# A change to a kernel

A Trainium2 kernel in Tile. Each change is traced through the code before it is run; then its result is given, and at the end why.

## The inputs

The reference program's inputs, by name, type and shape:

~~~text
L0_attn_x: float32 [4, 512, 256]
L0_attn_wq: float32 [2048, 256]
L0_attn_wk: float32 [512, 256]
L0_attn_wv: float32 [512, 256]
L0_attn_wo: float32 [256, 2048]
L0_attn_key_weights: float32 [16]
L0_ffn_router_w: float32 [256, 8]
L0_ffn_router_b: float32 [8]
L0_ffn_expert_w: float32 [8, 256, 256]
L0_ffn_expert_b: float32 [8, 256]
L0_ffn_proj_w: float32 [256, 256]
L0_ffn_proj_b: float32 [256]
L0_ffn_norm_w: float32 [256]
~~~

## The kernel

This version passes the check below. Parts that the changes do not touch are left out, as marked.

~~~python
import math
from contextlib import ExitStack
import concourse.bass as bass
import concourse.tile as tile
from concourse import mybir
from concourse.masks import make_causal_mask, make_identity, make_upper_triangular
from concourse._compat import with_exitstack
F32 = mybir.dt.float32
I32 = mybir.dt.int32
AF = mybir.ActivationFunctionType
ALU = mybir.AluOpType
AX = mybir.AxisListType
P = 128
B = 4
S = 512
D = 256
H = 16
KV = 4
G = H // KV
HD = 128
E = 8
NC = D // P
NT = S // P
HALF = HD // 2
BL = 32
NB = P // BL
PARTS = ((0, 1), (2,), (3,))
GB = 2
NK = GB * NT
SLOTS = 2 * NK + E - 1
PAIRS = (SLOTS + 1) // 2
LN_EPS = 1e-5
RMS_EPS = 1e-6
LOWEST = -3.0e38
def macaron_kernel(outer: tile.TileContext, *args):
    outer.close()
    outer.compile()
    with tile.TileContext(outer.nc, schedule_with_timeline_sim=True) as tc:
        macaron(tc, *args)
@with_exitstack
def macaron(ctx: ExitStack, tc: tile.TileContext, x, wq, wk, wv, wo, key_weights, router_w, router_b,
                   expert_w, expert_b, proj_w, proj_b, norm_w, cos, sin, ramp, out):
    nc = tc.nc
    const = ctx.enter_context(tc.tile_pool(name="const", bufs=1))
    work = ctx.enter_context(tc.tile_pool(name="work", bufs=2))
    small = ctx.enter_context(tc.tile_pool(name="small", bufs=3))
    psum = ctx.enter_context(tc.tile_pool(name="psum", bufs=2, space=bass.MemoryType.PSUM))
    dram = ctx.enter_context(tc.tile_pool(name="dram", bufs=1, space=bass.MemoryType.DRAM))
    xs = [const.tile([P, NT, D], F32, tag=f"x{b}", name=f"x{b}") for b in range(B)]
    rw = const.tile([P, NC, E], F32, tag="rw", name="rw")
    rb = const.tile([P, E], F32, tag="rb", name="rb")
    rmp = const.tile([P, E], F32, tag="rmp", name="rmp")
    pw = const.tile([P, NC, D], F32, tag="pw", name="pw")
    pb = const.tile([P, D], F32, tag="pb", name="pb")
    nw = const.tile([P, D], F32, tag="nw", name="nw")
    wq_sb = const.tile([P, NC, H * HD], F32, tag="wq", name="wq_sb")
    wk_sb = const.tile([P, NC, KV * HD], F32, tag="wk", name="wk_sb")
    wv_sb = const.tile([P, NC, KV * HD], F32, tag="wv", name="wv_sb")
    wo_sb = const.tile([P, H, D], F32, tag="wo", name="wo_sb")
    kws = const.tile([P, H], F32, tag="kws", name="kws")
    cos_sb = const.tile([P, S], F32, tag="cos", name="cos_sb")
    sin_sb = const.tile([P, S], F32, tag="sin", name="sin_sb")
    def load_x(b):
        nc.sync.dma_start(xs[b], x[b * S : (b + 1) * S, :].rearrange("(t p) d -> p t d", p=P))
    nc.sync.dma_start(xs[0][:, 0, :], x[:P, :])
# ... lines 66 to 68 left out
    places = [
        const.tile([P, NB, sum(t + 1 for t in ts), G * BL], F32, tag=f"turned{i}", name=f"turned{i}")
        for i, ts in enumerate(PARTS)
    ]
    def experts(who):
# ... lines 74 to 78 left out
        eb = work.tile([P, E, D], F32, tag="prT", name=f"eb_{who}")
# ... lines 80 to 94 left out
    def experts_late():
        ews = wq_sb.rearrange("p c n -> p (c n)").rearrange("p (j e c f) -> p j e c f", j=E // 2, e=2, c=NC)
        ebs = [a.rearrange("p c n -> p (c n)").rearrange("p (e f) -> p e f", f=D) for a in (wv_sb, wk_sb)]
        dense[1] = [ews[:, j] for j in range(E // 2)], [a[:, i : i + 2, :] for a in ebs for i in (0, 2)]
        for j in range(E // 2):
            e = 2 * j
            nc.sync.dma_start(
                ews[:, j].rearrange("p e c f -> p (e c) f"),
                expert_w[e : e + 2].rearrange("e (c p) f -> p (e c) f", p=P),
            )
            if j % 2 == 0:
                nc.sync.dma_start(
                    ebs[j // 2].rearrange("p e f -> p (e f)"),
                    expert_b[2 * j : 2 * j + 4, :].rearrange("e f -> (e f)").partition_broadcast(P),
                )
            yield
    dense = {0: experts(0)}
    nc.scalar.dma_start(pw, proj_w.rearrange("(c p) f -> p c f", p=P))
    nc.scalar.dma_start(pb, proj_b.partition_broadcast(P))
    nc.scalar.dma_start(nw, norm_w.partition_broadcast(P))
    nc.sync.dma_start(wk_sb, wk.rearrange("(c p) n -> p c n", p=P))
    nc.sync.dma_start(wv_sb, wv.rearrange("(c p) n -> p c n", p=P))
    nc.sync.dma_start(cos_sb, cos)
    nc.sync.dma_start(sin_sb, sin)
    nc.sync.dma_start(kws, key_weights.partition_broadcast(P))
    nc.sync.dma_start(wq_sb, wq.rearrange("(c p) n -> p c n", p=P))
    for b in range(2, B):
        load_x(b)
    nc.sync.dma_start(wo_sb, wo)
    wb = dram.tile([E, P, NC + 1, D], F32, tag="wb", name="wb")
    for i in range(E // 2):
        nc.sync.dma_start(
            wb[2 * i : 2 * i + 2, :, :NC, :].rearrange("e p c f -> p e (c f)"),
            dense[0][0][i].rearrange("p e c f -> p e (c f)"),
        )
    for j in range(E // 2):
        nc.sync.dma_start(wb[2 * j : 2 * j + 2, :, NC, :].rearrange("e p f -> p e f"), dense[0][1][j])
    ident = const.tile([P, P], F32, tag="ident", name="ident")
    make_identity(nc, ident)
    mask = const.tile([P, S], F32, tag="mask", name="mask")
    nc.gpsimd.memset(mask[:, : S - BL], 0.0)
    for a in range(NB):
        make_causal_mask(nc, mask[a * BL : (a + 1) * BL, S - BL :], mask_val=LOWEST)
    mhalf = const.tile([P, NT], F32, tag="mhalf", name="mhalf")
    nc.gpsimd.memset(mhalf, -0.5)
    before = const.tile([P, P], F32, tag="before", name="before")
    make_upper_triangular(nc, before, val=1.0, diag=False)
    ones = const.tile([P, P], F32, tag="ones", name="ones")
    nc.gpsimd.memset(ones, 1.0)
    tri = const.tile([P, E, E], F32, tag="tri", name="tri")
    nc.gpsimd.memset(tri, 1.0)
    nc.gpsimd.affine_select(
        out=tri, in_=tri, compare_op=ALU.is_gt, fill=0.0, base=0, pattern=[[1, E], [-1, E]], channel_multiplier=0
    )
    count = const.tile([P, P], F32, tag="count", name="count")
    nc.gpsimd.iota(count, pattern=[[1, P]], base=0, channel_multiplier=0, allow_small_or_imprecise_dtypes=True)
    tens = const.tile([P, NK], F32, tag="tens", name="tens")
    nc.gpsimd.iota(tens, pattern=[[P, NK]], base=0, channel_multiplier=0, allow_small_or_imprecise_dtypes=True)
    token = const.tile([P, NK], F32, tag="token", name="token")
    nc.gpsimd.iota(token, pattern=[[P, NK]], base=0, channel_multiplier=1, allow_small_or_imprecise_dtypes=True)
    nc.gpsimd.tensor_scalar_mul(nw, nw, 0.5)
    nc.gpsimd.tensor_scalar_mul(kws, kws, 1.0 / math.sqrt(HD))
    def layernorm(b, xn, who, ts=range(NT)):
        some = slice(ts[0], ts[-1] + 1)
        mv = small.tile([P, NT, 2], F32, tag="mv", name=f"mv_{who}")
        rstd = small.tile([P, NT], F32, tag="rstd", name=f"rstd_{who}")
        for t in ts:
            st = small.tile([P, nc.vector.BN_STATS_DIM], F32, tag="st", name=f"st_{who}_{t}")
            nc.vector.bn_stats(st, xs[b][:, t, :])
            nc.vector.bn_aggr(mv[:, t, :], st)
        nc.gpsimd.tensor_scalar_add(rstd[:, some], mv[:, some, 1], LN_EPS)
        nc.gpsimd.tensor_tensor(rstd[:, some], rstd[:, some], mhalf[:, some], ALU.pow)
        yield
        for t in ts:
            nc.vector.tensor_scalar(
                xn[:, t, :], xs[b][:, t, :], mv[:, t, 0:1], rstd[:, t : t + 1], ALU.subtract, ALU.mult
            )
        yield
    def transposed(xn, xnT, who, ts=range(NT), dense=False):
        some = slice(ts[0] * P, (ts[-1] + 1) * P)
        for c in range(NC):
            pt = psum.tile([P, S], F32, tag="pt", name=f"ptx_{who}_{c}")
            for t in ts:
                nc.tensor.transpose(pt[:, t * P : (t + 1) * P], xn[:, t, c * P : (c + 1) * P], ident)
            if c == 1 and dense:
                nc.vector.tensor_copy(xnT[c][:, some], pt[:, some])
            else:
                nc.scalar.copy(xnT[c][:, some], pt[:, some])
    def ffn_route(f, b, group=None, ts=range(NT), half=False):
        who = f"f{f}_{b}_{ts[0]}"
        n, some = len(ts), slice(ts[0], ts[-1] + 1)
        k = NT * (b - group.first) if group else 0
        if group:
            xn = work.tile([P, NT, D], F32, tag="xf", name=f"xn_{who}", bufs=1)
            xnT = [work.tile([P, 2, NC, P], F32, tag="xT", name=f"xnT_{who}_{c}") for c in range(NC)]
            xnT = [a.rearrange("p a c q -> p (a c q)") for a in xnT]
        else:
            if ts[0] == 0:
                both = work.tile([P, 2, NT * D], F32, tag="v", name=f"xn_{who}")
# ... lines 194 to 203 left out
        pl = psum.tile([P, NT, E], F32, tag="pj", name=f"pl_{who}")
# ... lines 205 to 210 left out
        def st8(tag, bufs=1):
            return small.tile([P, NT, E], F32, tag=tag, name=f"{tag}_{who}", bufs=bufs)[:, :n, :]
        def st1(tag):
            return small.tile([P, NT], F32, tag=tag, name=f"{tag}_{who}", bufs=1)[:, :n]
        def wide(a):
            return a.unsqueeze(2).to_broadcast([P, n, E])
        ramp_b = rmp.unsqueeze(1).to_broadcast([P, n, E])
        def pick(values, i):
            top, last = st1(f"top{i}"), st1(f"last{i}")
            hit = group.hits[:, i - 1, k : k + NT, :] if group else st8(f"hit{i}")
            nc.vector.tensor_reduce(top, values, AX.X, ALU.max)
            nc.vector.tensor_tensor(hit, values, wide(top), ALU.is_equal)
            nc.vector.tensor_tensor(hit, hit, ramp_b, ALU.mult)
            nc.vector.tensor_reduce(last, hit, AX.X, ALU.max)
            nc.vector.tensor_tensor(hit, hit, wide(last), ALU.is_equal)
            return top, hit
        lg, rest = st8("lg"), st8("rest")
        nc.vector.tensor_tensor(lg, pl[:, some, :], rb.unsqueeze(1).to_broadcast([P, n, E]), ALU.add)
        top1, hit1 = pick(lg, 1)
        nc.vector.scalar_tensor_tensor(rest, hit1, LOWEST, lg, ALU.mult, ALU.add)
        top2, hit2 = pick(rest, 2)
        e2, w1 = st1("e2"), st1("w1")
        nc.vector.tensor_tensor(e2, top2, top1, ALU.subtract)
        if group:
            nc.scalar.activation(e2, e2, AF.Exp)
        else:
            nc.scalar.activation(e2, e2, AF.Tanh, scale=0.5)
        for t in ts:
            nc.gpsimd.tensor_tensor(xn[:, t, :], xn[:, t, :], pb, ALU.add)
        yield
        if group:
            nc.vector.tensor_scalar_add(w1, e2, 1.0)
            nc.vector.reciprocal(w1, w1)
            nc.vector.tensor_scalar_mul(group.w[:, 0, k : k + NT], w1, 0.5)
            nc.vector.tensor_tensor(group.w[:, 1, k : k + NT], e2, group.w[:, 0, k : k + NT], ALU.mult)
            nc.vector.tensor_tensor(group.both[:, k : k + NT, :], hit1, hit2, ALU.add)
            for i in range(k, k + NT):
                nc.gpsimd.tensor_tensor(group.above[:, i + 1, :], group.above[:, i, :], group.both[:, i, :], ALU.add)
            nc.gpsimd.dma_start(group.res[rows, :].rearrange("(t p) d -> p t d", p=P), xn)
            return
        fw = st8("fw", 3)
        part = 0.25 if half else 0.5
        nc.vector.tensor_scalar(w1, e2, -part, part, ALU.mult, ALU.add)
        nc.vector.tensor_scalar(e2, e2, part, part, ALU.mult, ALU.add)
        nc.vector.tensor_tensor(hit1, hit1, wide(w1), ALU.mult)
        nc.vector.tensor_tensor(hit2, hit2, wide(e2), ALU.mult)
        nc.vector.tensor_tensor(fw, hit1, hit2, ALU.add)
        for i, t in enumerate(ts):
            fws[t] = fw[:, i, :]
    summed = []
    def sum_on_tensor(f, b, t, fw, acc):
        dg = work.tile([P, 4, P], F32, tag="pr", name="dg", bufs=5)
        for i, (_, e) in enumerate(summed):
            nc.gpsimd.tensor_scalar_mul(dg[:, i, :], ident, fw[:, e : e + 1])
        accT = work.tile([P, NC, P], F32, tag="accT", name=f"accT_{f}_{b}_{t}", bufs=1)
        pts = [psum.tile([P, P], F32, tag="pt", name=f"ptc_{f}_{b}_{t}_{c}") for c in range(NC)]
        terms = [(acc, ident)] + [(s, dg[:, i, :]) for i, (s, _) in enumerate(summed)]
        for i, (s, d) in enumerate(terms):
            for c in range(NC):
# ... lines 270 to 275 left out
    def ffn_experts(f, b, t, routed, weights, pairs=range(E // 2), acc=None):
        _, xnT, fws = routed
        ews, ebs = weights
        who = f"f{f}_{b}_{t}"
        first = acc is None
        if first:
            acc = work.tile([P, 2, D], F32, tag="ga", name=f"acc_{who}")[:, 0, :]
        for j in pairs:
            ph = psum.tile([P, 2, D], F32, tag="sc", name=f"ph_{who}_{j}", bufs=3)
            for c in range(NC):
                nc.tensor.matmul(
                    ph, xnT[c][:, t * P : (t + 1) * P], ews[j][:, :, c, :],
                    start=(c == 0), stop=(c == NC - 1),
                )
            h = work.tile([P, 2, D], F32, tag="h", name=f"h_{who}_{j}")
            nc.vector.tensor_tensor(h, ph, ebs[j], ALU.add)
            s = work.tile([P, 2, D], F32, tag="tb", name=f"s_{who}_{j}", bufs=3)
            nc.scalar.activation(s, h, AF.Silu)
            for i in range(2):
                e = 2 * j + i
                if f == 1 and t == NT - 1 and e >= E - 4:
                    summed.append((s[:, i, :], e))
                    continue
                if first and e == 2 * pairs[0]:
                    nc.vector.tensor_scalar_mul(acc, s[:, i, :], fws[t][:, e : e + 1])
                else:
                    nc.vector.scalar_tensor_tensor(acc, s[:, i, :], fws[t][:, e : e + 1], acc, ALU.mult, ALU.add)
        return acc
    def ffn_behind(f, b, weights):
        xn, xnT, fws = dense_routed[f, b]
        ews, ebs = weights
        for t in range(NT):
            acc = work.tile([P, 2, D], F32, tag="ga", name=f"acc_{f}_{b}_{t}")[:, 0, :]
            for j in range(E // 2):
                who = f"f{f}_{b}_{t}_{j}"
                ph = psum.tile([P, 2, D], F32, tag="pt", name=f"ph_{who}")
                for c in range(NC):
                    nc.tensor.matmul(
                        ph, xnT[c][:, t * P : (t + 1) * P], ews[j][:, :, c, :],
                        start=(c == 0), stop=(c == NC - 1),
                    )
                h = work.tile([P, 2, D], F32, tag="h", name=f"h_{who}")
                nc.vector.tensor_tensor(h, ph, ebs[j], ALU.add)
                s = work.tile([P, 2, D], F32, tag="tb", name=f"s_{who}", bufs=3)
                nc.scalar.activation(s, h, AF.Tanh, scale=0.5)
                yield
                nc.vector.scalar_tensor_tensor(h, s, 1.0, h, ALU.add, ALU.mult)
                for i in range(2):
                    e = 2 * j + i
                    if e == 0:
                        nc.vector.tensor_scalar_mul(acc, h[:, i, :], fws[t][:, 0:1])
                    else:
                        nc.vector.scalar_tensor_tensor(
                            acc, h[:, i, :], fws[t][:, e : e + 1], acc, ALU.mult, ALU.add
                        )
            running.append(ffn_finish(f, b, t, xn[:, t, :], acc))
    class Group:
        def __init__(self, f, first):
            self.f, self.first = f, first
            self.xn = dram.tile([NK * P, D], F32, tag=f"xn{f}", name=f"xn_dram{f}")
            self.res = dram.tile([NK * P, D], F32, tag=f"res{f}", name=f"res{f}")
            self.rows = dram.tile([SLOTS * P, D], F32, tag=f"rows{f}", name=f"rows{f}")
            def kept(shape, n, dtype=F32):
                return small.tile(shape, dtype, tag=n, name=f"{n}_{f}", bufs=1)
            self.hits = kept([P, 2, NK, E], "hits")
            self.both = kept([P, NK, E], "both")
            self.above = kept([P, NK + 1, E], "above")
            self.w = kept([P, 2, NK], "w")
            self.slot = kept([P, 2, NK], "slot", I32)
            self.source = kept([P, SLOTS], "source", I32)
            self.expert = kept([1, SLOTS], "expert", I32)
            nc.gpsimd.memset(self.above[:, 0, :], 0.0)
    def ffn_slots(g):
        f = g.f
        def tmp(shape, n, dtype=F32):
            return small.tile(shape, dtype, tag=n, name=f"{n}_{f}", bufs=1)
        def wide(shape, n):
            return work.tile(shape, F32, tag="pr", name=f"{n}_{f}", bufs=5)
        rank = psum.tile([P, NK + 1, E], F32, tag="pj", name=f"rank_{f}")
        nc.tensor.matmul(rank[:, :NK, :], ones, g.above[:, :NK, :], start=True, stop=False)
        nc.tensor.matmul(rank[:, :NK, :], before, g.both, start=False, stop=True)
        nc.tensor.matmul(rank[:, NK, :], ones, g.above[:, NK, :], start=True, stop=True)
        yield
        more = wide([P, E, NK], "more")
        nc.vector.tensor_tensor(
            more, rank[:, NK, :].unsqueeze(2).to_broadcast([P, E, NK]),
            tens.unsqueeze(1).to_broadcast([P, E, NK]), ALU.is_gt,
        )
        tiles, base = tmp([P, E], "tiles"), tmp([P, E], "base")
        nc.vector.tensor_reduce(tiles, more, AX.X, ALU.add)
        sums = wide([P, E, E], "lower")
        nc.vector.tensor_tensor(sums, tiles.unsqueeze(1).to_broadcast([P, E, E]), tri, ALU.mult)
        nc.vector.tensor_reduce(base, sums, AX.X, ALU.add)
        pos = wide([P, NK, E], "pos")
        nc.vector.scalar_tensor_tensor(
            pos, base.unsqueeze(1).to_broadcast([P, NK, E]), float(P), rank[:, :NK, :], ALU.mult, ALU.add
        )
        sel = wide([P, 2, NK, E], "sel")
        for i in range(2):
            nc.vector.tensor_tensor(sel[:, i], g.hits[:, i], pos, ALU.mult)
        slot = tmp([P, 2, NK], "slotf")
        nc.vector.tensor_reduce(slot, sel, AX.X, ALU.add)
        nc.vector.tensor_copy(g.slot, slot)
        yield
        upto = wide([P, SLOTS, E], "upto")[0:1]
        nc.vector.tensor_tensor(
            upto, base[0:1, :].unsqueeze(1).to_broadcast([1, SLOTS, E]),
            count[0:1, :SLOTS].unsqueeze(2).to_broadcast([1, SLOTS, E]), ALU.is_le,
        )
        number = tmp([P, SLOTS], "number")[0:1]
        nc.vector.tensor_reduce(number, upto, AX.X, ALU.add)
        nc.vector.tensor_scalar_add(g.expert, number, -1.0)
        tile_i, place_i = tmp([P, 2, NK], "tilei", I32), tmp([P, 2, NK], "placei", I32)
        nc.vector.tensor_single_scalar(tile_i, g.slot, 7, ALU.logical_shift_right)
        nc.vector.tensor_single_scalar(place_i, g.slot, P - 1, ALU.bitwise_and)
        tile_f, place_f = tmp([P, 2, NK], "tilef"), tmp([P, 2, NK], "placef")
        nc.vector.tensor_copy(tile_f, tile_i)
        nc.vector.tensor_copy(place_f, place_i)
        yield
        source = psum.tile([P, SLOTS], F32, tag="pt", name=f"source_{f}")
        for i in range(2):
            inn = work.tile([P, NK, SLOTS], F32, tag="h", name=f"inn_{f}_{i}")
            nc.vector.tensor_tensor(
                inn, count[:, :SLOTS].unsqueeze(1).to_broadcast([P, NK, SLOTS]),
                tile_f[:, i, :].unsqueeze(2).to_broadcast([P, NK, SLOTS]), ALU.is_equal,
            )
            nc.vector.tensor_tensor(inn, inn, token.unsqueeze(2).to_broadcast([P, NK, SLOTS]), ALU.mult)
            for j in range(GB):
                at = work.tile([P, NT, P], F32, tag="pr", name=f"at_{f}_{i}_{j}", bufs=5)
                nc.vector.tensor_tensor(
                    at, count.unsqueeze(1).to_broadcast([P, NT, P]),
                    place_f[:, i, j * NT : (j + 1) * NT].unsqueeze(2).to_broadcast([P, NT, P]), ALU.is_equal,
                )
                for t in range(NT):
                    k = j * NT + t
                    nc.tensor.matmul(
                        source, at[:, t, :], inn[:, k, :], start=(i == 0 and k == 0), stop=(i == 1 and k == NK - 1)
                    )
                yield
        nc.vector.tensor_copy(g.source, source)
    def slots_pair(g, p):
        n = min(2, SLOTS - 2 * p)
        who = f"{g.f}_{p}"
        wts = []
        xg = work.tile([P, 2, D], F32, tag="xg", name=f"xg_{who}")
        for m in range(n):
            i = 2 * p + m
            e = nc.sync.value_load(g.expert[0:1, i : i + 1], min_val=0, max_val=E - 1)
            wt = work.tile([P, 1, NC + 1, D], F32, tag="wt", name=f"wt_{who}_{m}", bufs=4)
            nc.sync.dma_start(wt, wb[bass.DynSlice(e, 1)].rearrange("e p c f -> p e c f"))
            wts.append(wt)
            nc.gpsimd.indirect_dma_start(
                xg[:, m, :], None, g.xn[:, :], bass.IndirectOffsetOnAxis(ap=g.source[:, i : i + 1], axis=0)
            )
        yield
        yield
        pt = psum.tile([P, 2, NC, P], F32, tag="pt", name=f"ptg_{who}")
        for m in range(n):
            for c in range(NC):
                nc.tensor.transpose(pt[:, m, c, :], xg[:, m, c * P : (c + 1) * P], ident)
        xT = work.tile([P, 2, NC, P], F32, tag="xT", name=f"xT_{who}", bufs=2)
        nc.scalar.copy(xT[:, :n], pt[:, :n])
        yield
        ph = psum.tile([P, 2, D], F32, tag="pt", name=f"phg_{who}")
        h = work.tile([P, 2, D], F32, tag="h", name=f"hg_{who}")
        for m in range(n):
            for c in range(NC):
                nc.tensor.matmul(ph[:, m, :], xT[:, m, c, :], wts[m][:, 0, c, :], start=(c == 0), stop=(c == NC - 1))
        for m in range(n):
            nc.vector.tensor_tensor(h[:, m, :], ph[:, m, :], wts[m][:, 0, NC, :], ALU.add)
        s = work.tile([P, 2, D], F32, tag="tb", name=f"sg_{who}", bufs=3)
        nc.scalar.activation(s[:, :n], h[:, :n], AF.Tanh, scale=0.5)
        yield
        nc.vector.scalar_tensor_tensor(h[:, :n], s[:, :n], 1.0, h[:, :n], ALU.add, ALU.mult)
        yield
        nc.sync.dma_start(g.rows[2 * p * P : (2 * p + n) * P, :].rearrange("(m p) d -> p m d", p=P), h[:, :n])
    def combine(g, k):
        who = f"{g.f}_{k}"
        ga = work.tile([P, 2, D], F32, tag="ga", name=f"ga_{who}")
# ... lines 455 to 461 left out
        acc = ga[:, 0, :]
        nc.vector.tensor_scalar_mul(acc, acc, g.w[:, 0, k : k + 1])
        nc.vector.scalar_tensor_tensor(acc, ga[:, 1, :], g.w[:, 1, k : k + 1], acc, ALU.mult, ALU.add)
        res = work.tile([P, D], F32, tag="res", name=f"res_{who}")
# ... lines 466 to 468 left out
    def ffn_finish(f, b, t, y, acc, last=False):
        who = f"f{f}_{b}_{t}"
        pt = psum.tile([P, NC, P], F32, tag="pt", name=f"ptc_{who}")
        for c in range(NC):
            nc.tensor.transpose(pt[:, c, :], acc[:, c * P : (c + 1) * P], ident)
        accT = work.tile([P, NC, P], F32, tag="accT", name=f"accT_{who}", bufs=1)
        nc.scalar.copy(accT, pt)
        yield
        yield from ffn_out(f, b, t, y, accT, last)
    def ffn_out(f, b, t, y, accT, last):
        who = f"f{f}_{b}_{t}"
        po = psum.tile([P, D], F32, tag="pj", name=f"po_{who}")
        for c in range(NC):
            nc.tensor.matmul(po, accT[:, c, :], pw[:, c, :], start=(c == 0), stop=(c == NC - 1))
        nc.vector.tensor_tensor(y, po, y, ALU.add)
        yield
        sq = work.tile([P, 2 * D], F32, tag="h", name=f"sq_{who}")[:, :D]
        ms = small.tile([P, 1], F32, tag="ms", name=f"ms_{who}")
        nc.scalar.activation(sq, y, AF.Square, accum_out=ms)
        nc.gpsimd.tensor_scalar(ms, ms, 1.0 / D, RMS_EPS, ALU.mult, ALU.add)
        nc.gpsimd.tensor_tensor(ms, ms, mhalf[:, 0:1], ALU.pow)
        yield
        nc.vector.scalar_tensor_tensor(y, y, ms, nw, ALU.mult, ALU.mult)
        (nc.vector if last else nc.gpsimd).tensor_tensor(xs[b][:, t, :], xs[b][:, t, :], y, ALU.add)
        if f == 1:
            r = b * S + t * P
            queue = nc.gpsimd if b < GB else nc.sync
            queue.dma_start(out[r : r + P, :], xs[b][:, t, :])
    def rope(dst, ps, who, scale=None):
        def blocks(a):
            return a.rearrange("p (k q) -> p k q", q=BL)
        tb = work.tile([P, S], F32, tag="tb", name=f"tb_{who}", bufs=3)
        lo, hi = slice(0, HALF), slice(HALF, HD)
        for o, i in ((lo, hi), (hi, lo)):
            if scale is None:
                nc.scalar.copy(tb[o, :], ps[i, :])
            else:
                nc.scalar.mul(tb[o, :], ps[i, :], scale[i, :])
        if scale is None:
            nc.vector.tensor_tensor(dst, blocks(ps), blocks(cos_sb), ALU.mult)
        else:
            nc.vector.scalar_tensor_tensor(dst, blocks(ps), scale, blocks(cos_sb), ALU.mult, ALU.mult)
        nc.vector.tensor_tensor(tb, tb, sin_sb, ALU.mult)
        nc.gpsimd.tensor_tensor(dst, dst, blocks(tb), ALU.subtract)
    def attn_prepare(b):
        who = f"a{b}"
        xn = work.tile([P, NT, D], F32, tag="xf", name=f"xn_{who}", bufs=1)
        yield from layernorm(b, xn, who)
        xnT = work.tile([P, NC, S], F32, tag="xnT", name=f"xnT_{who}")
        transposed(xn, [xnT[:, c, :] for c in range(NC)], who)
        yield
        v = work.tile([P, NT, KV * HD], F32, tag="v", name=f"v_{who}")
        for t in range(NT):
            pv = psum.tile([P, KV * HD], F32, tag="pj", name=f"pv_{who}_{t}")
            for c in range(NC):
                nc.tensor.matmul(
                    pv, xnT[:, c, t * P : (t + 1) * P], wv_sb[:, c, :], start=(c == 0), stop=(c == NC - 1)
                )
            nc.scalar.copy(v[:, t, :], pv)
            if t == 1:
                yield
        prep[b] = xnT, v
    def projected(xnT, w, h, who):
        ps = psum.tile([P, S], F32, tag="pj", name=f"pp_{who}")
        for c in range(NC):
            nc.tensor.matmul(
                ps, w[:, c, h * HD : (h + 1) * HD], xnT[:, c, :], start=(c == 0), stop=(c == NC - 1)
            )
        return ps
    def attn_k(b, kv, prep):
        kT = work.tile([P, S], F32, tag="kT", name=f"kT_{b}_{kv}")
        rope(kT.rearrange("p (k q) -> p k q", q=BL), projected(prep[0], wk_sb, kv, f"k_{b}_{kv}"), f"k_{b}_{kv}")
        return kT
    def attn_q(b, h, prep, qT):
        rope(qT[:, :, h % G, :], projected(prep[0], wq_sb, h, f"q_{b}_{h}"), f"q_{b}_{h}", kws[:, h : h + 1])
    def attn_scores(ts, part, qT, kT, who):
        turned = places[part]
        runs = sum(t + 1 for t in ts)
        first = 0
        for t in ts:
            nm = small.tile([P, NB], F32, tag="nm", name=f"nm_{who}_{t}")
            sums = small.tile([P, NB], F32, tag="sums", name=f"sums_{who}_{t}")
            prs = []
            for r in range(NB):
                n = (NB * t + r + 1) * BL
                ps = psum.tile([P, S], F32, tag="sc", name=f"ps_{who}_{t}_{r}", bufs=3)
                nc.tensor.matmul(ps[:, :n], qT[:, NB * t + r, :, :], kT[:, :n], start=True, stop=True)
                nc.vector.tensor_tensor_reduce(
                    out=ps[:, :n], in0=ps[:, :n], in1=mask[:, S - n :], scale=-1.0, scalar=-LOWEST,
                    op0=ALU.add, op1=ALU.min, accum_out=nm[:, r : r + 1],
                )
                pr = work.tile([P, S], F32, tag="pr", name=f"pr_{who}_{t}_{r}", bufs=5)
                nc.scalar.activation(
                    pr[:, :n], ps[:, :n], AF.Exp, bias=nm[:, r : r + 1], scale=-1.0, accum_out=sums[:, r : r + 1]
                )
                prs.append((n, pr))
            nc.vector.reciprocal(sums, sums)
            for r, (n, pr) in enumerate(prs):
                nc.scalar.mul(pr[:, :n], pr[:, :n], sums[:, r : r + 1])
                whole = n // P
                if whole:
                    nc.vector.transpose(
                        turned[:, :, first : first + whole, r * BL : (r + 1) * BL].rearrange("p c j q -> p j c q"),
                        pr[:, : whole * P].rearrange("p (j c i) -> p j c i", c=NB, i=BL),
                    )
                if whole * P < n:
                    nc.vector.transpose(
                        turned[:, : r + 1, first + t, r * BL : (r + 1) * BL],
                        pr[:, whole * P : n].rearrange("p (c i) -> p c i", i=BL),
                    )
            first += t + 1
        prT = work.tile([P, NB, NT * G * BL], F32, tag="prT", name=f"prT_{who}")
        for g in range(NB):
            for c in range(NB):
                nc.sync.dma_start(
                    prT[c * BL : (c + 1) * BL, g, : runs * P],
                    turned[g * BL : (g + 1) * BL, c, :, :].rearrange("p j x -> p (j x)"),
                )
        return prT
    def attn_values(b, kv, ts, prT, v):
        oTs = []
        first = 0
        for t in ts:
            who = f"{b}_{kv}_{t}"
            po = psum.tile([P, G, P], F32, tag="po", name=f"pa_{who}", bufs=1)
# ... lines 594 to 599 left out
            oT = work.tile([P, G, P], F32, tag="oT", name=f"oT_{who}")
# ... lines 601 to 603 left out
    def attn_out(b, kv, t, oT):
        pw_ = psum.tile([P, D], F32, tag="pt", name=f"pw_{b}_{kv}_{t}")
        for i in range(G):
            nc.tensor.matmul(
                pw_, oT[:, i, :], wo_sb[:, kv * G + i, :], start=(i == 0), stop=(i == G - 1)
            )
        nc.vector.tensor_tensor(xs[b][:, t, :], pw_, xs[b][:, t, :], ALU.add)
    def at_once(steps):
        for _ in steps:
            pass
    def ffn_dense(f, b, weights, ahead=None):
        routed = dense_routed.pop((f, b))
        late = None
        for t in range(NT):
            acc = ffn_experts(f, b, t, routed, weights)
            if late is not None:
                at_once(ffn_finish(f, b, t - 1, routed[0][:, t - 1, :], late))
            late = acc
            if t == 1 and ahead is not None:
                at_once(ahead)
        y = routed[0][:, NT - 1, :]
        if f == 1:
            at_once(ffn_out(f, b, NT - 1, y, sum_on_tensor(f, b, NT - 1, routed[2][NT - 1], late), True))
        else:
            at_once(ffn_finish(f, b, NT - 1, y, late))
    NU = KV * len(PARTS)
# ... lines 630 to 632 left out
    def project(g, heads):
        if g >= len(groups):
            return
        b, kv = groups[g]
        for i in heads:
            if i == 0:
                kTs[g] = attn_k(b, kv, prep[b])
                qTs[g] = work.tile([P, S // BL, G, BL], F32, tag="qT", name=f"qT_{b}_{kv}")
            attn_q(b, kv * G + i, prep[b], qTs[g])
    prTs = {}
    def score(n):
        if n < len(units):
            g, ts = units[n]
            who = "_".join(str(i) for i in (*groups[g], ts[0]))
            prTs[n] = attn_scores(ts, PARTS.index(ts), qTs[g], kTs[g], who)
    dense_routed = {}
    at_once(ffn_route(0, 0, ts=(0,)))
    at_once(ffn_route(0, 0, ts=(1, 2, 3)))
    ffn_dense(0, 0, dense[0], ffn_route(0, 1))
    routed = dense_routed.pop((0, 1))
    def experts_of(t, pairs=range(E // 2), acc=None):
        return ffn_experts(0, 1, t, routed, dense[0], pairs, acc)
    def finish(t, acc):
        at_once(ffn_finish(0, 1, t, routed[0][:, t, :], acc))
    def zeros(part):
        first = 0
        for t in PARTS[part]:
            for c in range(1, NB):
                nc.gpsimd.memset(places[part][:, c, first + t, : c * BL], 0.0)
            first += t + 1
    acc0 = experts_of(0)
    acc1 = experts_of(1)
    finish(0, acc0)
    at_once(attn_prepare(0))
    acc2 = experts_of(2, (2, 3))
    finish(1, acc1)
    acc3 = experts_of(3, (2, 3))
    project(0, (0,))
    acc2 = experts_of(2, (0,), acc2)
    project(0, (1,))
    acc3 = experts_of(3, (0,), acc3)
    project(0, (2,))
    acc2 = experts_of(2, (1,), acc2)
    project(0, (3,))
    acc3 = experts_of(3, (1,), acc3)
    zeros(0)
    score(0)
    finish(2, acc2)
    project(1, (0,))
    finish(3, acc3)
    project(1, (1,))
    zeros(1)
    zeros(2)
    score(1)
    PLACES = 4
    begin = {}
    def at(place, steps):
        begin.setdefault(place, []).append(steps)
    def routed_ffn(f, first, routes, slots):
        def route(b):
            if f not in gs:
                gs[f] = Group(f, first)
            yield from ffn_route(f, b, gs[f])
        def later(steps, *args):
            yield from steps(gs[f], *args)
        for b, place in zip((first, first + 1), routes):
            at(place, route(b))
        at(slots, later(ffn_slots))
        place = slots + 8
        for p in range(PAIRS):
            at(place + 2 * p, later(slots_pair, p))
        place += 2 * PAIRS + 5
        for k in range(NK):
            at(place + 3 * k, later(combine, k))
    def behind(f, b):
        yield from ffn_behind(f, b, dense[f])
    gs = {}
    L = PLACES * NU
    routed_ffn(0, 2, (0, 4), 10)
    routed_ffn(1, 0, (L + 20, 2 * L + 6), 2 * L + 14)
    for b in range(1, B):
        at(b * L - 28, attn_prepare(b))
    at(3 * L + 14, ffn_route(1, 2, half=True))
    at(43 * PLACES, experts_late())
    at(3 * L + 30, behind(1, 2))
    at(187, ffn_route(1, 3, ts=(0, 1)))
    at(187 + PLACES, ffn_route(1, 3, ts=(2,)))
    running = []
    def place(i):
        running.extend(begin.get(i, ()))
        for steps in list(running):
            if next(steps, "done") == "done":
                running.remove(steps)
    waiting = []
    for n, (g, ts) in enumerate(units):
        b, kv = groups[g]
        place(PLACES * n)
        part = PARTS.index(ts)
        project(g + (1 if part == 0 else 2), ((2, 3), (0,), (1,))[part])
        place(PLACES * n + 1)
        score(n + 2)
        place(PLACES * n + 2)
        for w in waiting:
            attn_out(*w)
        place(PLACES * n + 3)
        waiting = attn_values(b, kv, ts, prTs.pop(n), prep[b][1])
    for w in waiting:
        attn_out(*w)
    last = ffn_route(1, B - 1, ts=(3,))
    while running:
        next(last, None)
        place(None)
    ffn_dense(1, B - 1, dense[1], last)
def kernel(**inputs):
    import numpy as np
    import concourse.bacc as bacc
    from concourse.bass_utils import run_bass_kernel_spmd
    def given(name):
        return np.asarray(inputs["L0_" + name])
    def rows(a):
        return np.ascontiguousarray(a.T)
    inv_freq = np.float32(1.0) / np.power(np.float32(10000.0), np.arange(HALF, dtype=np.float32) / np.float32(HALF))
# ... lines 755 to 775 left out
    args = [
        nc.dram_tensor(f"in_{name}_dram", a.shape, mybir.dt.from_np(a.dtype), kind="ExternalInput").ap()
        for name, a in arrays.items()
    ]
    out = nc.dram_tensor("out_0_dram", (B * S, D), F32, kind="ExternalOutput").ap()
# ... lines 781 to 785 left out
~~~

## The check

Each version is built for the chip and then run in the instruction-level simulator with its race detector on. The run must end, and the outputs must be finite and agree with the reference within bounds. A version can fail by a data race, a semaphore race, a deadlock, NaN or inf, wrong values, a read of memory that it has not written, or a refusal by the build. The simulator fills memory that was never written with NaN and refuses most reads of bytes that still belong to an earlier tile. Tile gives a tile its slot at its first write; tiles of one tag take their slots in the order in which the code first writes them, while other ready work may be reordered; a deadlock over slots is found when the kernel is built.

## Change 1, to the kernel above

~~~diff
--- before.py
+++ after.py
@@ -25,10 +25,8 @@
 BL = 32
 NB = P // BL
 PARTS = ((0, 1), (2,), (3,))
-GB = 2
-NK = GB * NT
-SLOTS = 2 * NK + E - 1
-PAIRS = (SLOTS + 1) // 2
+MAXK = 3 * NT
+MAXS = 2 * MAXK + E - 1
 LN_EPS = 1e-5
 RMS_EPS = 1e-6
 LOWEST = -3.0e38
@@ -112,15 +110,14 @@
     nc.scalar.dma_start(pw, proj_w.rearrange("(c p) f -> p c f", p=P))
     nc.scalar.dma_start(pb, proj_b.partition_broadcast(P))
     nc.scalar.dma_start(nw, norm_w.partition_broadcast(P))
+    load_x(2)
     nc.sync.dma_start(wk_sb, wk.rearrange("(c p) n -> p c n", p=P))
     nc.sync.dma_start(wv_sb, wv.rearrange("(c p) n -> p c n", p=P))
     nc.sync.dma_start(cos_sb, cos)
     nc.sync.dma_start(sin_sb, sin)
     nc.sync.dma_start(kws, key_weights.partition_broadcast(P))
     nc.sync.dma_start(wq_sb, wq.rearrange("(c p) n -> p c n", p=P))
-    for b in range(2, B):
-        load_x(b)
-    nc.sync.dma_start(wo_sb, wo)
+    load_x(3)
     wb = dram.tile([E, P, NC + 1, D], F32, tag="wb", name="wb")
     for i in range(E // 2):
         nc.sync.dma_start(
@@ -129,6 +126,7 @@
         )
     for j in range(E // 2):
         nc.sync.dma_start(wb[2 * j : 2 * j + 2, :, NC, :].rearrange("e p f -> p e f"), dense[0][1][j])
+    nc.sync.dma_start(wo_sb, wo)
     ident = const.tile([P, P], F32, tag="ident", name="ident")
     make_identity(nc, ident)
     mask = const.tile([P, S], F32, tag="mask", name="mask")
@@ -148,10 +146,10 @@
     )
     count = const.tile([P, P], F32, tag="count", name="count")
     nc.gpsimd.iota(count, pattern=[[1, P]], base=0, channel_multiplier=0, allow_small_or_imprecise_dtypes=True)
-    tens = const.tile([P, NK], F32, tag="tens", name="tens")
-    nc.gpsimd.iota(tens, pattern=[[P, NK]], base=0, channel_multiplier=0, allow_small_or_imprecise_dtypes=True)
-    token = const.tile([P, NK], F32, tag="token", name="token")
-    nc.gpsimd.iota(token, pattern=[[P, NK]], base=0, channel_multiplier=1, allow_small_or_imprecise_dtypes=True)
+    tens = const.tile([P, MAXK], F32, tag="tens", name="tens")
+    nc.gpsimd.iota(tens, pattern=[[P, MAXK]], base=0, channel_multiplier=0, allow_small_or_imprecise_dtypes=True)
+    token = const.tile([P, MAXK], F32, tag="token", name="token")
+    nc.gpsimd.iota(token, pattern=[[P, MAXK]], base=0, channel_multiplier=1, allow_small_or_imprecise_dtypes=True)
     nc.gpsimd.tensor_scalar_mul(nw, nw, 0.5)
     nc.gpsimd.tensor_scalar_mul(kws, kws, 1.0 / math.sqrt(HD))
     def layernorm(b, xn, who, ts=range(NT)):
@@ -231,25 +229,20 @@
         top2, hit2 = pick(rest, 2)
         e2, w1 = st1("e2"), st1("w1")
         nc.vector.tensor_tensor(e2, top2, top1, ALU.subtract)
-        if group:
-            nc.scalar.activation(e2, e2, AF.Exp)
-        else:
-            nc.scalar.activation(e2, e2, AF.Tanh, scale=0.5)
+        nc.scalar.activation(e2, e2, AF.Tanh, scale=0.5)
         for t in ts:
             nc.gpsimd.tensor_tensor(xn[:, t, :], xn[:, t, :], pb, ALU.add)
         yield
+        part = 0.25 if half or group else 0.5
         if group:
-            nc.vector.tensor_scalar_add(w1, e2, 1.0)
-            nc.vector.reciprocal(w1, w1)
-            nc.vector.tensor_scalar_mul(group.w[:, 0, k : k + NT], w1, 0.5)
-            nc.vector.tensor_tensor(group.w[:, 1, k : k + NT], e2, group.w[:, 0, k : k + NT], ALU.mult)
+            for i, sign in enumerate((-part, part)):
+                nc.vector.tensor_scalar(group.w[:, i, k : k + NT], e2, sign, part, ALU.mult, ALU.add)
             nc.vector.tensor_tensor(group.both[:, k : k + NT, :], hit1, hit2, ALU.add)
             for i in range(k, k + NT):
                 nc.gpsimd.tensor_tensor(group.above[:, i + 1, :], group.above[:, i, :], group.both[:, i, :], ALU.add)
             nc.gpsimd.dma_start(group.res[rows, :].rearrange("(t p) d -> p t d", p=P), xn)
             return
         fw = st8("fw", 3)
-        part = 0.25 if half else 0.5
         nc.vector.tensor_scalar(w1, e2, -part, part, ALU.mult, ALU.add)
         nc.vector.tensor_scalar(e2, e2, part, part, ALU.mult, ALU.add)
         nc.vector.tensor_tensor(hit1, hit1, wide(w1), ALU.mult)
@@ -330,77 +323,80 @@
                         )
             running.append(ffn_finish(f, b, t, xn[:, t, :], acc))
     class Group:
-        def __init__(self, f, first):
-            self.f, self.first = f, first
-            self.xn = dram.tile([NK * P, D], F32, tag=f"xn{f}", name=f"xn_dram{f}")
-            self.res = dram.tile([NK * P, D], F32, tag=f"res{f}", name=f"res{f}")
-            self.rows = dram.tile([SLOTS * P, D], F32, tag=f"rows{f}", name=f"rows{f}")
+        def __init__(self, f, bs):
+            self.f, self.first, self.nb = f, bs[0], len(bs)
+            self.nk = nk = self.nb * NT
+            self.slots = slots = 2 * nk + E - 1
+            self.pairs = (slots + 1) // 2
+            self.xn = dram.tile([nk * P, D], F32, tag=f"xn{f}", name=f"xn_dram{f}")
+            self.res = dram.tile([nk * P, D], F32, tag=f"res{f}", name=f"res{f}")
+            self.rows = dram.tile([slots * P, D], F32, tag=f"rows{f}", name=f"rows{f}")
             def kept(shape, n, dtype=F32):
                 return small.tile(shape, dtype, tag=n, name=f"{n}_{f}", bufs=1)
-            self.hits = kept([P, 2, NK, E], "hits")
-            self.both = kept([P, NK, E], "both")
-            self.above = kept([P, NK + 1, E], "above")
-            self.w = kept([P, 2, NK], "w")
-            self.slot = kept([P, 2, NK], "slot", I32)
-            self.source = kept([P, SLOTS], "source", I32)
-            self.expert = kept([1, SLOTS], "expert", I32)
+            self.hits = kept([P, 2, MAXK, E], "hits")[:, :, :nk]
+            self.both = kept([P, MAXK, E], "both")[:, :nk]
+            self.above = kept([P, MAXK + 1, E], "above")[:, : nk + 1]
+            self.w = kept([P, 2, MAXK], "w")[:, :, :nk]
+            self.slot = kept([P, 2, MAXK], "slot", I32)[:, :, :nk]
+            self.source = kept([P, MAXS], "source", I32)[:, :slots]
+            self.expert = kept([1, MAXS], "expert", I32)[:, :slots]
             nc.gpsimd.memset(self.above[:, 0, :], 0.0)
     def ffn_slots(g):
-        f = g.f
+        f, nk, slots = g.f, g.nk, g.slots
         def tmp(shape, n, dtype=F32):
             return small.tile(shape, dtype, tag=n, name=f"{n}_{f}", bufs=1)
         def wide(shape, n):
             return work.tile(shape, F32, tag="pr", name=f"{n}_{f}", bufs=5)
-        rank = psum.tile([P, NK + 1, E], F32, tag="pj", name=f"rank_{f}")
-        nc.tensor.matmul(rank[:, :NK, :], ones, g.above[:, :NK, :], start=True, stop=False)
-        nc.tensor.matmul(rank[:, :NK, :], before, g.both, start=False, stop=True)
-        nc.tensor.matmul(rank[:, NK, :], ones, g.above[:, NK, :], start=True, stop=True)
-        yield
-        more = wide([P, E, NK], "more")
+        rank = psum.tile([P, nk + 1, E], F32, tag="pj", name=f"rank_{f}")
+        nc.tensor.matmul(rank[:, :nk, :], ones, g.above[:, :nk, :], start=True, stop=False)
+        nc.tensor.matmul(rank[:, :nk, :], before, g.both, start=False, stop=True)
+        nc.tensor.matmul(rank[:, nk, :], ones, g.above[:, nk, :], start=True, stop=True)
+        yield
+        more = wide([P, E, nk], "more")
         nc.vector.tensor_tensor(
-            more, rank[:, NK, :].unsqueeze(2).to_broadcast([P, E, NK]),
-            tens.unsqueeze(1).to_broadcast([P, E, NK]), ALU.is_gt,
+            more, rank[:, nk, :].unsqueeze(2).to_broadcast([P, E, nk]),
+            tens[:, :nk].unsqueeze(1).to_broadcast([P, E, nk]), ALU.is_gt,
         )
         tiles, base = tmp([P, E], "tiles"), tmp([P, E], "base")
         nc.vector.tensor_reduce(tiles, more, AX.X, ALU.add)
         sums = wide([P, E, E], "lower")
         nc.vector.tensor_tensor(sums, tiles.unsqueeze(1).to_broadcast([P, E, E]), tri, ALU.mult)
         nc.vector.tensor_reduce(base, sums, AX.X, ALU.add)
-        pos = wide([P, NK, E], "pos")
+        pos = wide([P, nk, E], "pos")
         nc.vector.scalar_tensor_tensor(
-            pos, base.unsqueeze(1).to_broadcast([P, NK, E]), float(P), rank[:, :NK, :], ALU.mult, ALU.add
+            pos, base.unsqueeze(1).to_broadcast([P, nk, E]), float(P), rank[:, :nk, :], ALU.mult, ALU.add
         )
-        sel = wide([P, 2, NK, E], "sel")
+        sel = wide([P, 2, nk, E], "sel")
         for i in range(2):
             nc.vector.tensor_tensor(sel[:, i], g.hits[:, i], pos, ALU.mult)
-        slot = tmp([P, 2, NK], "slotf")
+        slot = tmp([P, 2, MAXK], "slotf")[:, :, :nk]
         nc.vector.tensor_reduce(slot, sel, AX.X, ALU.add)
         nc.vector.tensor_copy(g.slot, slot)
         yield
-        upto = wide([P, SLOTS, E], "upto")[0:1]
+        upto = wide([P, slots, E], "upto")[0:1]
         nc.vector.tensor_tensor(
-            upto, base[0:1, :].unsqueeze(1).to_broadcast([1, SLOTS, E]),
-            count[0:1, :SLOTS].unsqueeze(2).to_broadcast([1, SLOTS, E]), ALU.is_le,
+            upto, base[0:1, :].unsqueeze(1).to_broadcast([1, slots, E]),
+            count[0:1, :slots].unsqueeze(2).to_broadcast([1, slots, E]), ALU.is_le,
         )
-        number = tmp([P, SLOTS], "number")[0:1]
+        number = tmp([P, MAXS], "number")[0:1, :slots]
         nc.vector.tensor_reduce(number, upto, AX.X, ALU.add)
         nc.vector.tensor_scalar_add(g.expert, number, -1.0)
-        tile_i, place_i = tmp([P, 2, NK], "tilei", I32), tmp([P, 2, NK], "placei", I32)
+        tile_i, place_i = (tmp([P, 2, MAXK], n, I32)[:, :, :nk] for n in ("tilei", "placei"))
         nc.vector.tensor_single_scalar(tile_i, g.slot, 7, ALU.logical_shift_right)
         nc.vector.tensor_single_scalar(place_i, g.slot, P - 1, ALU.bitwise_and)
-        tile_f, place_f = tmp([P, 2, NK], "tilef"), tmp([P, 2, NK], "placef")
+        tile_f, place_f = (tmp([P, 2, MAXK], n)[:, :, :nk] for n in ("tilef", "placef"))
         nc.vector.tensor_copy(tile_f, tile_i)
         nc.vector.tensor_copy(place_f, place_i)
         yield
-        source = psum.tile([P, SLOTS], F32, tag="pt", name=f"source_{f}")
+        source = psum.tile([P, slots], F32, tag="pt", name=f"source_{f}")
         for i in range(2):
-            inn = work.tile([P, NK, SLOTS], F32, tag="h", name=f"inn_{f}_{i}")
+            inn = work.tile([P, nk, slots], F32, tag="h", name=f"inn_{f}_{i}")
             nc.vector.tensor_tensor(
-                inn, count[:, :SLOTS].unsqueeze(1).to_broadcast([P, NK, SLOTS]),
-                tile_f[:, i, :].unsqueeze(2).to_broadcast([P, NK, SLOTS]), ALU.is_equal,
+                inn, count[:, :slots].unsqueeze(1).to_broadcast([P, nk, slots]),
+                tile_f[:, i, :].unsqueeze(2).to_broadcast([P, nk, slots]), ALU.is_equal,
             )
-            nc.vector.tensor_tensor(inn, inn, token.unsqueeze(2).to_broadcast([P, NK, SLOTS]), ALU.mult)
-            for j in range(GB):
+            nc.vector.tensor_tensor(inn, inn, token[:, :nk].unsqueeze(2).to_broadcast([P, nk, slots]), ALU.mult)
+            for j in range(g.nb):
                 at = work.tile([P, NT, P], F32, tag="pr", name=f"at_{f}_{i}_{j}", bufs=5)
                 nc.vector.tensor_tensor(
                     at, count.unsqueeze(1).to_broadcast([P, NT, P]),
@@ -409,12 +405,12 @@
                 for t in range(NT):
                     k = j * NT + t
                     nc.tensor.matmul(
-                        source, at[:, t, :], inn[:, k, :], start=(i == 0 and k == 0), stop=(i == 1 and k == NK - 1)
+                        source, at[:, t, :], inn[:, k, :], start=(i == 0 and k == 0), stop=(i == 1 and k == nk - 1)
                     )
-                yield
+            yield
         nc.vector.tensor_copy(g.source, source)
     def slots_pair(g, p):
-        n = min(2, SLOTS - 2 * p)
+        n = min(2, g.slots - 2 * p)
         who = f"{g.f}_{p}"
         wts = []
         xg = work.tile([P, 2, D], F32, tag="xg", name=f"xg_{who}")
@@ -492,7 +488,7 @@
         (nc.vector if last else nc.gpsimd).tensor_tensor(xs[b][:, t, :], xs[b][:, t, :], y, ALU.add)
         if f == 1:
             r = b * S + t * P
-            queue = nc.gpsimd if b < GB else nc.sync
+            queue = nc.gpsimd if b < 2 else nc.sync
             queue.dma_start(out[r : r + P, :], xs[b][:, t, :])
     def rope(dst, ps, who, scale=None):
         def blocks(a):
@@ -645,72 +641,32 @@
             g, ts = units[n]
             who = "_".join(str(i) for i in (*groups[g], ts[0]))
             prTs[n] = attn_scores(ts, PARTS.index(ts), qTs[g], kTs[g], who)
-    dense_routed = {}
-    at_once(ffn_route(0, 0, ts=(0,)))
-    at_once(ffn_route(0, 0, ts=(1, 2, 3)))
-    ffn_dense(0, 0, dense[0], ffn_route(0, 1))
-    routed = dense_routed.pop((0, 1))
-    def experts_of(t, pairs=range(E // 2), acc=None):
-        return ffn_experts(0, 1, t, routed, dense[0], pairs, acc)
-    def finish(t, acc):
-        at_once(ffn_finish(0, 1, t, routed[0][:, t, :], acc))
-    def zeros(part):
-        first = 0
-        for t in PARTS[part]:
-            for c in range(1, NB):
-                nc.gpsimd.memset(places[part][:, c, first + t, : c * BL], 0.0)
-            first += t + 1
-    acc0 = experts_of(0)
-    acc1 = experts_of(1)
-    finish(0, acc0)
-    at_once(attn_prepare(0))
-    acc2 = experts_of(2, (2, 3))
-    finish(1, acc1)
-    acc3 = experts_of(3, (2, 3))
-    project(0, (0,))
-    acc2 = experts_of(2, (0,), acc2)
-    project(0, (1,))
-    acc3 = experts_of(3, (0,), acc3)
-    project(0, (2,))
-    acc2 = experts_of(2, (1,), acc2)
-    project(0, (3,))
-    acc3 = experts_of(3, (1,), acc3)
-    zeros(0)
-    score(0)
-    finish(2, acc2)
-    project(1, (0,))
-    finish(3, acc3)
-    project(1, (1,))
-    zeros(1)
-    zeros(2)
-    score(1)
     PLACES = 4
     begin = {}
     def at(place, steps):
         begin.setdefault(place, []).append(steps)
-    def routed_ffn(f, first, routes, slots):
+    def routed_ffn(f, bs, routes, slots, pairs, sums):
         def route(b):
             if f not in gs:
-                gs[f] = Group(f, first)
+                gs[f] = Group(f, bs)
             yield from ffn_route(f, b, gs[f])
         def later(steps, *args):
             yield from steps(gs[f], *args)
-        for b, place in zip((first, first + 1), routes):
+        for b, place in zip(bs, routes):
             at(place, route(b))
         at(slots, later(ffn_slots))
-        place = slots + 8
-        for p in range(PAIRS):
-            at(place + 2 * p, later(slots_pair, p))
-        place += 2 * PAIRS + 5
-        for k in range(NK):
-            at(place + 3 * k, later(combine, k))
+        for p in range((2 * len(bs) * NT + E) // 2):
+            at(pairs(p), later(slots_pair, p))
+        for k in range(len(bs) * NT):
+            at(sums(k), later(combine, k))
     def behind(f, b):
         yield from ffn_behind(f, b, dense[f])
-    gs = {}
+    gs, dense_routed = {}, {}
     L = PLACES * NU
-    routed_ffn(0, 2, (0, 4), 10)
-    routed_ffn(1, 0, (L + 20, 2 * L + 6), 2 * L + 14)
-    for b in range(1, B):
+    routed_ffn(0, (1, 2, 3), (-24, -20, -14), -8, lambda p: p - 1, lambda k: 20 + k if k < NT else 20 + 2 * k)
+    routed_ffn(1, (0, 1), (L + 20, 2 * L + 6), 2 * L + 14, lambda p: 2 * L + 22 + 2 * p, lambda k: 2 * L + 51 + 3 * k)
+    at(31, attn_prepare(1))
+    for b in range(2, B):
         at(b * L - 28, attn_prepare(b))
     at(3 * L + 14, ffn_route(1, 2, half=True))
     at(43 * PLACES, experts_late())
@@ -723,12 +679,60 @@
         for steps in list(running):
             if next(steps, "done") == "done":
                 running.remove(steps)
+    def zeros(part):
+        first = 0
+        for t in PARTS[part]:
+            for c in range(1, NB):
+                nc.gpsimd.memset(places[part][:, c, first + t, : c * BL], 0.0)
+            first += t + 1
+    at_once(ffn_route(0, 0, ts=(0,)))
+    at_once(ffn_route(0, 0, ts=(1, 2, 3)))
+    routed = dense_routed.pop((0, 0))
+    def experts_of(t, pairs=range(E // 2), acc=None):
+        return ffn_experts(0, 0, t, routed, dense[0], pairs, acc)
+    def finish(t, acc):
+        at_once(ffn_finish(0, 0, t, routed[0][:, t, :], acc))
+    steps = iter(range(-24, 0))
+    def on(n):
+        for _ in range(n):
+            place(next(steps))
+    acc0 = experts_of(0)
+    acc1 = experts_of(1)
+    finish(0, acc0)
+    on(6)
+    acc2 = experts_of(2, (2, 3))
+    finish(1, acc1)
+    acc3 = experts_of(3, (2, 3))
+    acc2 = experts_of(2, (0, 1), acc2)
+    finish(2, acc2)
+    on(4)
+    acc3 = experts_of(3, (0, 1), acc3)
+    finish(3, acc3)
+    at_once(attn_prepare(0))
+    on(6)
+    for i in range(G):
+        project(0, (i,))
+        on(1)
+    zeros(0)
+    score(0)
+    on(1)
+    project(1, (0,))
+    on(1)
+    project(1, (1,))
+    on(1)
+    zeros(1)
+    zeros(2)
+    score(1)
+    on(1)
     waiting = []
     for n, (g, ts) in enumerate(units):
         b, kv = groups[g]
         place(PLACES * n)
         part = PARTS.index(ts)
-        project(g + (1 if part == 0 else 2), ((2, 3), (0,), (1,))[part])
+        ahead = g + (1 if part == 0 else 2), ((2, 3), (0,), (1,))[part]
+        late = {7: (), 8: (), 9: ((4, (0, 1)), (4, (2,))), 10: ((4, (3,)), (5, (0,)))}
+        for some in late.get(n, (ahead,)):
+            project(*some)
         place(PLACES * n + 1)
         score(n + 2)
         place(PLACES * n + 2)
~~~

### Trace

1. The hunks, in order.
- Constants: `MAXK = 12` and `MAXS = 31` replace `GB`, `NK`, `SLOTS`, `PAIRS`.
- Loads: `load_x(2)` moves ahead of the weights, `load_x(3)` stands alone, and `wo_sb` is loaded after the `wb` copies.
- `tens` and `token` grow to [128,12].
- `ffn_route`: the group weights come from Tanh, and `w1` is not written for a group.
- `Group` takes `bs`. Its `small` tiles have MAX sizes and are sliced.
- `ffn_slots`: lengths `nk` and `slots`, with one yield per `i`.
- `slots_pair` uses `g.slots`; the output queue tests `b < 2`.
- Schedule: batches 1 to 3 are routed in FFN 0, places start at -24, pairs come every place, and projections for units 7 to 10 shift.

2. Sizes. Group 0 has nk = 12, slots = 31, pairs = 16, and the loop gives (24+8)//2 = 16. Pair 15 has n = min(2, 31-30) = 1. Group 1 has nk = 8, slots = 23, and (16+8)//2 = 12 pairs. The most tiles used is 24 + 7 = 31. One expert gets at most 1536 tokens, and `tens` ends at 1408, so `is_gt` counts at most 12 tiles. `count[:, :31]` lies inside 128 columns. Token numbers end at 1535, inside the 1536 rows of `self.xn`.

3. Shared tag sizes. `inn` is 12*31 = 372 floats in tag `h` (512). `upto` is 248 and `sel` 192 in tag `pr` (512). `rank` is 104 floats and `source` 31, each within one bank. PSUM keeps pt 2, pj 2, sc 3, po 1 = 8 banks.

4. SBUF total in bytes per partition, padded to 32.
- const: xs 16384; rw, rb, rmp 128; pw, pb, nw 4096; wq 16384; wk and wv 8192; wo 16384; kws 64; cos and sin 4096; turned 6144+6144+8192 = 20480; ident, before, ones, count 2048; mask 2048; mhalf 32; tri 256; tens and token 128. Sum 90720.
- work: v, prT, qT 49152; xf, xT, ga, h, kT, oT, xg 28672; xnT 8192; tb 6144; pr 10240; accT 1024; wt 12288; res 2048. Sum 117760.
- small: six triple tags 576; hit1, hit2, lg, rest 512; fw 384; six st1 tags 192; kept 768+384+416+96+96+128+128 = 2016; tmp 32+32+96+128+4*96 = 672. Sum 4352.
The total is 212832. The Trainium skill's SBUF page gives 224 - 16, about 208 KiB, which is 212992. The printed tiles fit, with next to nothing spare. Some lines are left out (`experts` among them), so the margin is thin but no printed line breaks it.

5. Weights. Before: 0.5/(1+exp(d)) and exp(d) times that. Now: 0.25 - 0.25*tanh(d/2) and 0.25 + 0.25*tanh(d/2), with d = top2 - top1. These are 0.5*sigmoid(-d) and 0.5*sigmoid(d), the same values. `part` is defined before the group branch. Is the unwritten `w1` read? In the group path no line reads it, and a slot comes only at a first write.

6. Sliced views. `group.above[:, i + 1, :]` reaches index 12 of 13, and index 0 is set by memset. Batch b uses k = 4*(b - first): 0, 4, 8 for group 0. All of `hits`, `both` and `w` are written for k 0 to 11 before use. With nk = 8 the views of `slot` have row stride 12, and writer and reader use the same view.

7. Place count before the loop. `on` runs 6+4+6+4+1+1+1+1 = 24 times, exhausting `range(-24, 0)` exactly. Routes start at -24, -20, -14 and slots at -8. The last gap of 6 equals the earlier 4 to 10, and the first gap of 4 equals 0 to 4. The left-out yields of `ffn_route` are the same, so the third route ends ahead of `ffn_slots`.

8. `ffn_slots` of group 0: rank at -8, slot at -7, expert at -6, i=0 at -5, i=1 at -4, `g.source` at -3. Pair 0 starts at -1, after both index tiles are written. The PSUM group for `source` starts at i=0,k=0 and stops at i=1,k=11. It stays open across `score(0)`, but its `pt` tile owns its bank, so another start flag does not clear its bits.

9. Pairs every place. Pair p at place a: loads at a, transposes at a+2, matmul at a+3, tanh factor at a+4, row DMA at a+5. `xg` (2): pair p's transposes precede pair p+2's gather in code, as the older generator runs first. `h` (2): the DMA of p at a+5 precedes the write of p+2. `xT` (2): written a+2, read a+3.
`wt` (4, two per pair): pair p+2 writes at a+2, while pair p reads at a+3. Can this lock? The release of p's `wt` needs `phg_p`, which needs `wt_p`, `xT_p` and a `pt` slot. The `pt` tiles ahead of it are `phg_{p-1}` and `ptg_p`, neither needing `wt_{p+2}`. Ready work may pass the waiting load, so there is no cycle.

10. Rows before sums. Pair 15 starts at 14 and issues its row DMA at 19. The first `combine` starts at 20, so the write precedes the gather in code and is an ordinary dependency on a DRAM tile.

11. Sums at 20, 21, 22, 23, then 28, 30 up to 42. `res` (2) is held through the finish steps, so sum k+2 may ask before sum k's last step is traced. Sum k's last step needs `pj` and `h` tiles taken ahead of those of sum k+2, and nothing in it needs the newer `res`. `accT` (1): `ffn_out` of k runs before the finish of k+1 in each place. The start of `combine` is partly left out; the steps keep first-in order in any case.

12. `attn_prepare(1)` at 31 must read finished `xs[1]`. Sum 3 starts at 23 and has eight places for its steps. `ffn_finish` takes four, leaving four for the opening of `combine`. Seven lines are left out there, holding the gathers and yields, and three more at the end of `combine`. With two gathers written as a loop, at most about three yields remain, so the last add lands near 29 or 30. The shown lines do not contradict this.

13. Projections. `attn_prepare(1)` takes steps at 31, 32, 33, 34, 35 and sets `prep[1]` at 35. Unit 9 begins with place(36), then projects group 4 heads 0, 1, 2. Unit 10 projects head 3 and head 0 of group 5 before `score(12)`. Unit 11 projects head 1 of group 5 by the usual rule. `qT` for group 5 takes group 3's slot, whose last reader `score(11)` ran in unit 9. The unit order itself is left out.

14. Dense part for batch 0. `ga` (2): acc0 is finished before acc2's first write, acc1 before acc3's. acc2 and acc3 start with pair 2, so e = 4 initialises, and pairs 0 and 1 then add. All four expert sums end before `zeros(0)` and `score(0)`, so neither weights nor the `prT` slot is overwritten early.

15. Group 1 reuses the bufs=1 tags at place 68. Group 0's last reader of `w` and `slot` starts at 42. Its pair places (118+2p) and sum places (147+3k) equal the old ones.

16. Weighing. No printed line gives a fault. The riskiest new access is the `wt` load two pairs ahead of the release, closed by the acyclic `pt` chain in step 9. What remains is the thin SBUF margin and the left-out opening of `combine`. The forecast is a pass.

Verdict before the run: it passes the check (chance of passing: 70 in 100).

### Result

The version passed the check.

## Why change 1 passed

A near version read memory that it had not written, or went out of bounds:

~~~text
RuntimeError: Attempt to read data for sbuf tensor source_0_419 (id: 93) accessed memory that's uninitialized
~~~

From that version to this one:

~~~diff
--- before.py
+++ after.py
@@ -408,5 +408,5 @@
                         source, at[:, t, :], inn[:, k, :], start=(i == 0 and k == 0), stop=(i == 1 and k == nk - 1)
                     )
-                yield
+            yield
         nc.vector.tensor_copy(g.source, source)
     def slots_pair(g, p):
@@ -664,7 +664,7 @@
     gs, dense_routed = {}, {}
     L = PLACES * NU
-    routed_ffn(0, (1, 2, 3), (-20, -16, -12), -6, lambda p: p - 2, lambda k: 18 + k if k < NT else 22 + 2 * k)
+    routed_ffn(0, (1, 2, 3), (-24, -20, -14), -8, lambda p: p - 1, lambda k: 20 + k if k < NT else 20 + 2 * k)
     routed_ffn(1, (0, 1), (L + 20, 2 * L + 6), 2 * L + 14, lambda p: 2 * L + 22 + 2 * p, lambda k: 2 * L + 51 + 3 * k)
-    at(30, attn_prepare(1))
+    at(31, attn_prepare(1))
     for b in range(2, B):
         at(b * L - 28, attn_prepare(b))
@@ -693,5 +693,5 @@
     def finish(t, acc):
         at_once(ffn_finish(0, 0, t, routed[0][:, t, :], acc))
-    steps = iter(range(-20, 0))
+    steps = iter(range(-24, 0))
     def on(n):
         for _ in range(n):
@@ -700,5 +700,5 @@
     acc1 = experts_of(1)
     finish(0, acc0)
-    on(5)
+    on(6)
     acc2 = experts_of(2, (2, 3))
     finish(1, acc1)
@@ -710,5 +710,5 @@
     finish(3, acc3)
     at_once(attn_prepare(0))
-    on(3)
+    on(6)
     for i in range(G):
         project(0, (i,))
~~~

The place most likely to break is the hand-set timetable between `ffn_slots` and `slots_pair`. `g.source` gets its only write from `nc.vector.tensor_copy(g.source, source)` at the end of `ffn_slots`, and `indirect_dma_start` reads it as row offsets. A dependency of the read on the write exists only if the write is traced before the read.

Here `ffn_slots` starts at -8. With one `yield` per `i`, its steps fall at -8, -7, -6, -5 and -4, and the copy at -3. `lambda p: p - 1` starts pair 0 at -1.

The near version started `ffn_slots` at -6 and yielded after each `j`. With three batches that makes six matmul steps, at -3 to 2, and the copy at 3. Its `p - 2` started pair 0 at -2, so the gather was traced before any write. The message names `source_0_419` as uninitialized; the reader is likely pair 0's gather.

Both edits matter. By count (not run), a yield per `j` from -8 puts the copy at 1, after pair 0 at -1; one yield per `i` from -6 puts it at -1, after `p - 2` has started pair 0 at -2. The rule, that the first write must be traced before the read, rests on the code's generator order and the message.

On a chip. No chip run of this version is shown, and a pass in the simulator leaves that open.

The trace in hindsight. The forecast was right. Step 8 decided it: `g.source` at -3, pair 0 at -1. Step 16 nevertheless called the `wt` load the riskiest access; the near run points to `g.source`.
Step 9 is false in "The `pt` tiles ahead of it are `phg_{p-1}` and `ptg_p`": when a+2 is 4n+2 with n at least 1 (`waiting` is empty in unit 0), `attn_out` takes `pw_` from the same tag before `phg_p`. The passed build settles that no slot deadlock arises.
The recount of step 4 gives 212832 bytes; the build accepted the space. Step 12 rested on left-out lines of `combine` and a guess of "about three yields"; the pass settles that the values agree. Steps 7 and 13 also leaned on left-out lines, for route yields and unit order.

To carry over. When a change moves the start places of generators or grows the batch count behind a yielding loop, count the yields up to the writing step and compare its place with the first reader's start.
